# A change to a kernel

A Trainium2 kernel in raw Bass. Each change is traced through the code before it is run; then its result is given, and at the end why.

## The inputs

The reference program's inputs, by name, type and shape:

~~~text
x: float32 [8, 256, 1024]
ctx_4096: float32 [8, 256, 1024]
mask_1x1xSxS2_bk0: bool [1, 1, 256, 256]
g_xattn: float32 [1]
g_ffn: float32 [1]
L0_xattn_Wq: float32 [1024, 4096]
L0_xattn_Wk: float32 [1024, 1024]
L0_xattn_Wv: float32 [1024, 1024]
L0_xattn_Wo: float32 [4096, 1024]
L0_ffn_W_base: float32 [1024, 1024]
L0_ffn_b_base: float32 [1024]
L0_ffn_W_gate: float32 [8, 1024]
L0_ffn_W_thr: float32 [1, 1024]
L0_ffn_b_thr: float32 [1]
L0_ffn_A: float32 [8, 16, 1024]
L0_ffn_B: float32 [8, 1024, 16]
~~~

## The kernel

This version passes the check below. Parts that the changes do not touch are left out, as marked.

~~~python
import concourse.bass as bass
from concourse import mybir
from contextlib import ExitStack
F32 = mybir.dt.float32
F32R = mybir.dt.float32r
F16 = mybir.dt.float16
U8 = mybir.dt.uint8
ALU = mybir.AluOpType
ACT = mybir.ActivationFunctionType
AX = mybir.AxisListType.X
P = 128
NB, S, D = 8, 256, 1024
HQ, HK, DH = 32, 8, 128
GQ = HQ // HK
ROWS = NB * S
PAIR = 2 * S
NP = ROWS // PAIR
TP = PAIR // P
DC = D // P
E, R = 8, 16
# ... lines 21 to 26 stand in the diff
WS = 64.0
QS = 4.0
# ... lines 29 to 32 left out
BS = 8.0
PAIRS_PER_HALF = 2
NIT = 2 * HK
# ... lines 36 to 41 stand in the diff
        return
    eng.wait_ge(sem, value)
def build(nc, x, ctx, mask, g_xattn, g_ffn, wq, wk, wv, wo, w_base, b_base, w_gate, w_thr, b_thr, a_dn, b_up,
          tables, out):
    x_rows = x.rearrange("b s d -> (b s) d")
    ctx_rows = ctx.rearrange("b s d -> (b s) d")
    out_rows = out.rearrange("b s d -> (b s) d")
    mask_rows = mask.rearrange("a b t s -> (a b t) s").rearrange("(k p) s -> p k s", p=P)
    k_scr = nc.dram_tensor("k_scr", (HK, NP, P, 2 * PAIR), F16, kind="Internal").ap()
    v_scr = nc.dram_tensor("v_scr", (HK, NP, P, TP * 2 * DH), F16, kind="Internal").ap()
    xn_scr = nc.dram_tensor("xn_scr", (NP, P, 2 * DC * PAIR), F16, kind="Internal").ap()
    x1_scr = nc.dram_tensor("x1_scr", (ROWS, D), F32, kind="Internal").ap()
    with ExitStack() as whole:
        def sem(name):
            return whole.enter_context(nc.semaphore(name))
        def sb(stack, name, shape, dt):
            return stack.enter_context(nc.sbuf_tensor(name, shape, dt))
        bank = [whole.enter_context(nc.psum_tensor(f"bank{i}", [P, 512], F32)) for i in range(8)]
        tab = sb(whole, "tab", [P, 2 * S + P], F32)
        cos_k, sin_k, ident = tab[:, 0:S], tab[:, S:2 * S], tab[:, 2 * S:2 * S + P]
# ... lines 62 to 64 left out
        gates = sb(whole, "gates", [P, 8], F32)
# ... lines 66 to 72 left out
        ctx_raw = sb(ph1, "ctx_raw", [P, TP, D], F32)
        x_raw = sb(ph1, "x_raw", [P, TP, D], F32)
        wv_hi = sb(ph1, "wv_hi", [P, DC, D], F16)
        wv_lo = sb(ph1, "wv_lo", [P, DC, D], F16)
        ct_hi = sb(ph1, "ct_hi", [P, DC, PAIR], F16)
        ct_lo = sb(ph1, "ct_lo", [P, DC, PAIR], F16)
        xst = sb(ph1, "xst", [P, 2, DC, PAIR], F16)
        NST1 = 3
        wst1 = sb(ph1, "wst1", [P, NST1, D], F32)
        kst = sb(ph1, "kst", [P, 2, 2, PAIR], F16)
        vst = sb(ph1, "vst", [P, HK, TP, 2, DH], F16)
        ka = sb(ph1, "ka", [P, 2, PAIR], F32)
        kb = sb(ph1, "kb", [P, PAIR], F32)
        stats = sb(ph1, "stats", [P, TP, 12], F32)
        mv = sb(ph1, "mv", [P, TP, 16], F32)
        mask_u8 = sb(ph1, "mask_u8", [P, 2, S], U8)
# ... lines 89 to 114 left out
        ph3 = ExitStack()
        wb_raw = sb(ph3, "wb_raw", [P, DC, D], F32)
        sb(ph3, "gap_wo_even", [P, 2, GQ, D], F16)
        bias_row = sb(ph3, "bias_row", [P, D], F32)
        b_raw = sb(ph3, "b_raw", [P, DC, E, R], F32)
        gsm = sb(ph3, "gsm", [P, 2, 64], F32)
        hw = sb(ph3, "hw", [P, E * R], F32)
        hwt = sb(ph3, "hwt", [P, 2, P], F16)
        stats3 = sb(ph3, "stats3", [P, 2, 12], F32)
# ... lines 124 to 139 stand in the diff
        a_raw, gt_raw = wst2[:, 0, :], wst2[:, 1, :]
# ... lines 141 to 143 left out
        tab_in = sem("tab_in")
        mask_in = sem("mask_in")
        g_in = sem("g_in")
        setup_dve = sem("setup_dve")
        ones_set = sem("ones_set")
        mask_tr = sem("mask_tr")
        tanh_g = sem("tanh_g")
        ctx_in = [sem(f"ctx_in{t}") for t in range(TP)]
        x_in = [sem(f"x_in{t}") for t in range(TP)]
# ... lines 153 to 158 left out
        tr_done = sem("tr_done")
        tr_hi = sem("tr_hi")
        tr_lo = sem("tr_lo")
# ... lines 162 to 169 left out
        v_lo = sem("v_lo")
        ln1_stat = sem("ln1_stat")
        ln1_rstd = sem("ln1_rstd")
        ln1 = sem("ln1")
        mhalf_set = sem("mhalf_set")
        k_out = [sem("k_out0"), sem("k_out1")]
        v_out = sem("v_out")
# ... lines 177 to 183 left out
        y_out = [sem("y_out0"), sem("y_out1")]
        q_done = sem("q_done")
        q_a = sem("q_a")
        q_read = sem("q_read")
# ... lines 188 to 191 left out
        tanh_done = sem("tanh_done")
# ... lines 193 to 198 left out
        den_read = sem("den_read")
# ... lines 200 to 207 left out
        y_done = [sem("y_done0"), sem("y_done1")]
        y_added = [sem("y_added0"), sem("y_added1")]
        wb_in = [sem("wb_in0"), sem("wb_in1")]
        bup_in = sem("bup_in")
        g3_in = sem("g3_in")
        b3_in = sem("b3_in")
        x1_in = [sem(f"x1_in{t}") for t in range(NX)]
        tr3_done = sem("tr3_done")
        tr3_hi = sem("tr3_hi")
        tr3_lo = sem("tr3_lo")
# ... lines 218 to 220 left out
        ln3 = sem("ln3")
# ... lines 222 to 231 left out
        ffn_done = sem("ffn_done")
# ... lines 233 to 281 stand in the diff
                    if n - NST1 < 8:
                        sp.wait_ge(wk_lo_set, n - NST1 + 1)
                    else:
                        sp.wait_ge(wv_lo_set, n - NST1 - 8 + 1)
                if n < 8:
                    src, c = wk[:, n * DH:(n + 1) * DH], DC
                else:
# ... lines 289 to 295 stand in the diff
                sp.wait_ge(k_lo, q * HK + g + 1)
                sp.dma_start(k_scr[g, q, :, :], kst[:, g % 2, :, :].rearrange("p a t -> p (a t)")
                             ).then_inc(k_out[g % 2], 16)
            def store_xn(q, more):
                sp.wait_ge(tr_lo, after_bank(q, more, "x", 7))
# ... lines 301 to 314 left out
            def pair_io(q, more_ctx):
                for g in range(HK):
                    store_k(q, g)
                    if isinstance(q, int) and q == 0 and g < TP:
                        load_first(g)
                for t in range(TP):
                    if t == TP - 1:
                        for r in range(TP):
                            sp.wait_ge(tr_done, after_bank(q, True, "x", 7))
                            sp.dma_start(x_raw[:, r, :], x_rows[bass.ds(q * PAIR + PAIR + r * P, P), :]
                                         ).then_inc(x_in[r], 16)
                    if more_ctx:
                        sp.wait_ge(tr_done, after_bank(q, True, "ctx", 2 * t + 1))
                        sp.dma_start(ctx_raw[:, t, :], ctx_rows[bass.ds(q * PAIR + 2 * PAIR + t * P, P), :]
# ... lines 329 to 345 stand in the diff
                if j < 4:
                    src = wq[2 * j * P:(2 * j + 2) * P, bass.ds(g * GQ * DH, GQ * DH)].rearrange(
                        "(c p) n -> p c n", p=P)
                    dst = wst2[:, j % 2, :].rearrange("p (c n) -> p c n", c=2)
                else:
# ... lines 351 to 356 stand in the diff
                sp.dma_start(vt[:, b, :, :, :].rearrange("p t a d -> p (t a d)"), v_scr[g, q, :, :]
                             ).then_inc(kv_in[b], 16)
            def load_xn(b, half):
                sp.dma_start(xn[:, b, :, :, :].rearrange("p a c t -> p (a c t)"),
                             xn_scr[half * PAIRS_PER_HALF + b, :, :]).then_inc(xn_in[b], 16)
# ... lines 362 to 366 left out
            def store_y(b, half):
                sp.dma_start(y_rows(x1_scr, b, half), y[:, b, :, :]).then_inc(y_out[b], 16)
            sp.wait_ge(k_done, HK * NP)
# ... lines 370 to 377 stand in the diff
            sp.wait_ge(tr_done, NTR1)
            for k in range(2):
                sp.wait_ge(k_out[k], 16 * HK * NP // 2)
# ... lines 381 to 434 left out
            with sp.Fori(HK + 1, NIT - 1) as it:
                loads(it, 1, it - HK)
            loads(NIT - 1, 1, HK - 1, last=True)
# ... lines 438 to 445 stand in the diff
            sp.dma_start(a_raw, a_dn.rearrange("e r d -> (e r) d")).then_inc(g3_in, 16)
            sp.dma_start(gt_raw[0:E, :], w_gate).then_inc(g3_in, 16)
# ... lines 448 to 480 stand in the diff
        def _(pool):
            nc.gpsimd.memset(mhalf[:, :], -0.5).then_inc(mhalf_set, 1)
            pool.wait_ge(mhalf_set, 1)
            def inverse_std(stat, rstd, n, m):
                pool.wait_ge(stat, 8 * n + 8)
                nc.gpsimd.tensor_tensor(m[:, 3:4], m[:, 2:3], mhalf[:, :], ALU.pow).then_inc(rstd, 1)
            def wv_low(n):
                f, j = divmod(n - 8, 4)
                w = wst1[:, n % NST1, :]
                cols = (slice(None), slice(2 * j, 2 * j + 2), slice(f * 512, (f + 1) * 512))
                pool.wait_ge(wv_hi_set, n - 7)
                nc.gpsimd.tensor_scalar(w, w, WS, 1.0, ALU.mult, ALU.mult).then_inc(wv_scaled, 1)
# ... lines 493 to 503 stand in the diff
                                            ).then_inc(k_lo, 1)
                    if isinstance(q, int) and q == 0:
# ... lines 506 to 514 stand in the diff
                    pool.wait_ge(exp_done, 2 * s + b + 1)
# ... lines 516 to 539 left out
            for u in range(NX):
                biased(NT - NX + u, u)
                if u < NX - 2:
# ... lines 543 to 559 stand in the diff
                if n < 8:
                    dst, c, done = wk_hi[:, :, n * DH:(n + 1) * DH], DC, wk_hi_set
                else:
# ... lines 563 to 570 stand in the diff
                    at_least(act, q_done, 8 * it if not isinstance(it, int) or it > 0 else 0)
                    dst = wq_s[par][:, 0, 2 * j:2 * j + 2, :].rearrange("p c n -> p (c n)")
# ... lines 573 to 580 left out
            def pair(q, more):
                for g in range(HK):
                    act.wait_ge(k_roped, HK * q + g + 1)
                    at_least(act, k_out[g % 2], 16 * (4 * q + g // 2))
                    nc.scalar.activation(kst[:, g % 2, 0, :], ka[:, g % 2, :], ACT.Copy).then_inc(k_hi, 1)
                    if isinstance(q, int) and q == 0:
# ... lines 587 to 593 stand in the diff
                            continue
# ... lines 595 to 604 stand in the diff
                        split_piece(v, v, 0, 0)
                    t, f = divmod(v, 2)
# ... lines 607 to 658 left out
            o_high(NSTEP - 1, PAIRS_PER_HALF - 1, GQ - 1)
            def bank3_hi(n, dst, src, scale=1.0):
# ... lines 661 to 674 stand in the diff
                    xt_high(i + 1, 1 - par)
                act.wait_ge(gmax, i + 1)
                nc.scalar.activation(gsm[:, par, 0:E], bank[6][:, E * R:E * R + E], ACT.Exp,
                                     bias=gsm[:, par, 9:10], scale=1.0 / WS).then_inc(gexp, 1)
# ... lines 679 to 691 left out
        def _(dve):
            setup = [0]
            def link(ins):
                setup[0] += 1
                ins.then_inc(setup_dve, 1)
# ... lines 697 to 718 stand in the diff
                if j < 4:
                    hi, lo = (wq_s[par][:, k, 2 * j:2 * j + 2, :].rearrange("p c n -> p (c n)") for k in range(2))
# ... lines 721 to 741 left out
            def statistics(stat, n, src, st, m):
                for k in range(2):
                    i = nc.vector.bn_stats(st[:, 6 * k:6 * k + 6], src[:, 512 * k:512 * k + 512])
                i.then_inc(stat, 1)
                groups = st.rearrange("p (g k) -> p g k", k=3)
                dve.wait_ge(stat, 8 * n + 1)
                nc.vector.tensor_reduce(m[:, 1:2], groups[:, :, 1], AX, ALU.add).then_inc(stat, 1)
                dve.wait_ge(stat, 8 * n + 2)
                nc.vector.tensor_scalar(m[:, 0:1], m[:, 1:2], 0.25, None, ALU.mult).then_inc(stat, 1)
                dve.wait_ge(stat, 8 * n + 3)
                nc.vector.tensor_scalar(m[:, 4:8], groups[:, :, 1], m[:, 0:1], None, ALU.subtract).then_inc(stat, 1)
                dve.wait_ge(stat, 8 * n + 4)
                nc.vector.scalar_tensor_tensor(m[:, 8:12], m[:, 4:8], D / 4.0, m[:, 4:8], ALU.mult, ALU.mult
                                               ).then_inc(stat, 1)
                dve.wait_ge(stat, 8 * n + 5)
                nc.vector.tensor_tensor(m[:, 12:16], m[:, 8:12], groups[:, :, 2], ALU.add).then_inc(stat, 1)
                dve.wait_ge(stat, 8 * n + 6)
                nc.vector.tensor_reduce(m[:, 1:2], m[:, 12:16], AX, ALU.add).then_inc(stat, 1)
                dve.wait_ge(stat, 8 * n + 7)
                nc.vector.tensor_scalar(m[:, 2:3], m[:, 1:2], 1.0 / D, EPS, ALU.mult, ALU.add).then_inc(stat, 1)
# ... lines 762 to 774 stand in the diff
                half = [P // 2, 2, S]
                lo, hi = slice(0, P // 2), slice(P // 2, P)
                nc.vector.tensor_tensor(ra[:, :].rearrange(two, b=2), src[:, :].rearrange(two, b=2),
# ... lines 778 to 794 left out
                q_low(0)
# ... lines 796 to 802 stand in the diff
                    rope(bank[2 + g % 2], ka[:, g % 2, :], kb, cos_k, sin_k, kr_a, kr_read, k_roped, n)
                    if isinstance(q, int) and q == 0:
                        for m in first_pieces(g):
# ... lines 806 to 822 stand in the diff
                        split_piece(v, v, 0)
                    t, f = divmod(v, 2)
                    dve.wait_ge(v_hi, 2 * TP * q + v + 1)
# ... lines 826 to 831 stand in the diff
                pair(q, True)
            pair(NP - 1, False)
# ... lines 834 to 881 left out
            steps(0, 0, first=True)
            with dve.Fori(0, NIT // 2 - 1) as j:
                steps(2 * j + 1, 1)
# ... lines 885 to 892 stand in the diff
            def bank3_lo(n, dst, hi, src, scale=1.0):
                dve.wait_ge(tr3_hi, n + 1)
                nc.vector.scalar_tensor_tensor(dst, src, scale, hi, ALU.mult, ALU.subtract).then_inc(tr3_lo, 1)
            banks = list(weight_banks())
            def banks_beside(k):
# ... lines 898 to 922 stand in the diff
                    cols = slice(512 * f, 512 * f + 512)
                    nc.vector.scalar_tensor_tensor(out_t[:, par, cols], bank[2 * par + f][:, :], gates[:, 5:6],
                                                   x1t[:, slot, cols], ALU.mult, ALU.add).then_inc(out_set, 1)
            def tile(i, u, first=False, more=1):
# ... lines 927 to 951 left out
                nc.vector.tensor_tensor(hw[:, :].rearrange("p (e r) -> p e r", e=E),
                                        bank[6][:, 0:E * R].rearrange("p (e r) -> p e r", e=E),
# ... lines 954 to 960 stand in the diff
            def sum_chain(dve, G, i):
# ... lines 962 to 979 left out
        def _(pe):
            mm = nc.tensor.matmul
            def three(dst, st_hi, st_lo, mv_hi, mv_lo, start, stop):
                mm(dst, st_hi, mv_hi, start=start, stop=False)
                mm(dst, st_hi, mv_lo, start=False, stop=False)
                return mm(dst, st_lo, mv_hi, start=False, stop=stop)
            def transpose4(done, dst, srcs):
                for k, src in enumerate(srcs):
# ... lines 988 to 1002 stand in the diff
                                                mask_f[:, k, c * P:(c + 1) * P], ident)
# ... lines 1004 to 1007 left out
            def q_part(n, qbank, par, b, h, part):
                if part == 0:
                    at_least(pe, q_read, n - 1)
                cols = slice(h * DH, (h + 1) * DH)
                for c in range(4 * part, 4 * part + 4):
                    i = three(bank[qbank][:, :], wq_s[par][:, 0, c, cols], wq_s[par][:, 1, c, cols],
                              xn[:, b, 0, c, :], xn[:, b, 1, c, :], c == 0, c == DC - 1)
                if part == 1:
                    i.then_inc(q_done, 1)
# ... lines 1017 to 1022 left out
            def pair(q, more):
                for g in range(HK):
                    if isinstance(q, int) and q == 0:
                        pe.wait_ge(wk_lo_set, g + 1)
                    if g == 0:
                        pe.wait_ge(tr_lo, DC + 16 * q)
                    at_least(pe, kr_read, HK * q + max(g - 1, 0))
                    for c in range(DC):
                        w = slice(g * DH, (g + 1) * DH)
# ... lines 1032 to 1038 stand in the diff
                    for k, (slot, kind, m) in transposes(more):
# ... lines 1040 to 1052 stand in the diff
                    if v < 2:
                        pe.wait_ge(wv_lo_set, 4 + 4 * v)
# ... lines 1055 to 1065 left out
            def av(p, pb):
                at_least(pe, o_lo, p)
                for b in range(2):
                    pe.wait_ge(p_hi, 2 * p + b + 1)
                    pe.wait_ge(p_lo, 2 * p + b + 1)
                    for k in range(2):
                        t = 2 * b + k
# ... lines 1073 to 1089 stand in the diff
                    b_now, h = divmod(u, GQ)
                    lagged = not (first and u < GQ)
                    ends = last and u == SPI - 1
# ... lines 1093 to 1107 left out
                    if not ends:
                        if nu == 0:
                            pe.wait_ge(w_lo, 8 * it + 8 + 4)
# ... lines 1111 to 1119 stand in the diff
                        if h == 0:
# ... lines 1121 to 1175 stand in the diff
                pe.wait_ge(tr3_lo, NTR3W + 2 * i + 2)
                at_least(pe, hw_set, i)
# ... lines 1178 to 1217 left out
def kernel(**inputs):
# ... lines 1219 to 1223 left out
    def give(name, a):
        arrays[name] = a
        args.append(nc.dram_tensor(name, a.shape, mybir.dt.from_np(a.dtype), kind="ExternalInput").ap())
# ... lines 1227 to 1233 left out
~~~

## The check

Each version is built for the chip and then run in the instruction-level simulator with its race detector on. The run must end, and the outputs must be finite and agree with the reference within bounds. A version can fail by a data race, a semaphore race, a deadlock, NaN or inf, wrong values, a read of memory that it has not written, or a refusal by the build. The simulator fills memory that was never written with NaN and refuses most reads of bytes that still belong to an earlier tile.

## Change 1, to the kernel above

~~~diff
--- before.py
+++ after.py
@@ -21,6 +21,7 @@
 NG = E + 1
 HGW = E * R + NG
 NT = ROWS // P
+GROUPS = (2, 0, 1, 3)
 EPS = 1e-5
 ATTN_MULT = 0.08838834764831845
 MAX_ATTN = 30.0
@@ -36,6 +37,8 @@
 SPI = PAIRS_PER_HALF * GQ
 NSTEP = NIT * SPI
 FIRST_Q = 2 * TP - 1
+FIRST_W1 = 3
+FIRST_XT = 6
 LAG = GQ
 def at_least(eng, sem, value):
     if isinstance(value, int) and value <= 0:
@@ -124,16 +127,16 @@
         mv3 = sb(ph3, "mv3", [P, 2, 16], F32)
         thr_bias = sb(ph3, "thr_bias", [P, 8], F32)
         sb(ph3, "gap_small", [P, 1600], F32)
-        NX = 4
+        NX = TP
         x1t = sb(ph3, "x1t", [P, NX, D], F32)
-        out_t = sb(ph3, "out_t", [P, 2, D], F32)
-        sb(ph3, "gap_y", [P, 2, D], F32)
+        sb(ph3, "gap_y", [P, TP, D], F32)
         ag_hi = sb(ph3, "ag_hi", [P, DC, HGW + 1], F16)
         ag_lo = sb(ph3, "ag_lo", [P, DC, HGW + 1], F16)
         bt_hi = sb(ph3, "bt_hi", [P, D], F16)
         bt_lo = sb(ph3, "bt_lo", [P, D], F16)
         sb(ph3, "gap_e", [P, 1968], F32)
-        sb(ph3, "gap_wo_odd", [P, 2, GQ, D], F16)
+        out_t = sb(ph3, "out_t", [P, 2, D], F32)
+        sb(ph3, "gap_wo_odd", [P, 2, D], F32)
         xn2 = sb(ph3, "xn2", [P, 2, D], F32)
         xt_hi = sb(ph3, "xt_hi", [P, 2, DC, P], F16)
         xt_lo = sb(ph3, "xt_lo", [P, 2, DC, P], F16)
@@ -233,49 +236,43 @@
         out_set = sem("out_set")
         out_out = [sem("out_out0"), sem("out_out1")]
         NTR1 = 2 * DC * NP
+        TR_BANKS = (0, 1, 6, 7)
         def transposes(more):
             order = []
             for v in range(2 * TP):
                 if more and v >= 2:
                     order.append((v, "ctx", v - 2))
-                order.append((v if more else v // 2, "x", v))
+                beside = range(3 * (v - 5), min(3 * (v - 4), DC)) if more else range(2 * v, min(2 * v + 2, DC))
+                order += [(v, "x", m) for m in beside if m >= 0]
             if more:
                 order += [(2 * TP, "ctx", 6), (2 * TP, "ctx", 7)]
             return list(enumerate(order))
         def first_pieces(g):
             return [range(3, 5), range(5, 7), range(7, 9), range(9, 11), range(11, 13), range(13, 14), range(14, 15),
                     range(15, 16)][g]
-        def norm_slots(q):
-            first = isinstance(q, int) and q == 0
-            return [(3 + t if first else 2 * t, t) for t in range(TP)]
         def after_bank(q, more, kind, which):
             return DC + 16 * q + 1 + [k for k, (_, a, b) in transposes(more) if (a, b) == (kind, which)][0]
         NTR3W = 2 * DC + DC + 2
+        W_BANKS = (2, 3, 0, 1)
         def weight_banks():
             n = 0
             for f in range(2):
                 for c in range(DC):
                     yield (n, wb_hi[:, c, f * 512:(f + 1) * 512], wb_lo[:, c, f * 512:(f + 1) * 512],
-                           bank[n % 2][:, :], WS)
+                           bank[W_BANKS[n % 4]][:, :], WS)
                     n += 1
             for c in range(DC):
-                yield n, ag_hi[:, c, 0:HGW], ag_lo[:, c, 0:HGW], bank[n % 2][:, 0:HGW], WS
+                yield n, ag_hi[:, c, 0:HGW], ag_lo[:, c, 0:HGW], bank[W_BANKS[n % 4]][:, 0:HGW], WS
                 n += 1
             for f in range(2):
                 yield (n, bt_hi[:, f * 512:(f + 1) * 512], bt_lo[:, f * 512:(f + 1) * 512],
-                       bank[n % 2][:, :], BS)
+                       bank[W_BANKS[n % 4]][:, :], BS)
                 n += 1
         def beside(k):
-            return range(3 * k + 3, min(3 * k + 6, NTR3W))
+            return range(4 * k + 4, min(4 * k + 8, NTR3W))
         block = whole.enter_context(nc.Block())
         @block.sync
         def _(sp):
-            sp.dma_start(tab[:, :], tables).then_inc(tab_in, 16)
-            for t in range(TP):
-                sp.dma_start(ctx_raw[:, t, :], ctx_rows[t * P:(t + 1) * P, :]).then_inc(ctx_in[t], 16)
-            sp.dma_start(mask_u8[:, :, :], mask_rows).then_inc(mask_in, 16)
-            sp.dma_start(gates[:, 0:1], g_xattn.partition_broadcast(P)).then_inc(g_in, 16)
-            sp.dma_start(gates[:, 1:2], g_ffn.partition_broadcast(P)).then_inc(g_in, 16)
             def load_w(n):
                 f, j = divmod(n % 8, 4)
                 if n >= NST1:
@@ -289,7 +286,19 @@
                     src, c = wv[2 * j * P:(2 * j + 2) * P, f * 512:(f + 1) * 512], 2
                 sp.dma_start(wst1[:, n % NST1, :].rearrange("p (c n) -> p c n", c=c),
                              src.rearrange("(c p) n -> p c n", p=P)).then_inc(wst1_in[n % NST1], 16)
-            for n in range(8):
+            sp.dma_start(tab[:, :], tables).then_inc(tab_in, 16)
+            def load_ctx(tiles):
+                for t in tiles:
+                    sp.dma_start(ctx_raw[:, t, :], ctx_rows[t * P:(t + 1) * P, :]).then_inc(ctx_in[t], 16)
+            load_ctx(range(2))
+            load_w(0)
+            load_ctx(range(2, TP))
+            load_w(1)
+            load_w(2)
+            sp.dma_start(mask_u8[:, :, :], mask_rows).then_inc(mask_in, 16)
+            sp.dma_start(gates[:, 0:1], g_xattn.partition_broadcast(P)).then_inc(g_in, 16)
+            sp.dma_start(gates[:, 1:2], g_ffn.partition_broadcast(P)).then_inc(g_in, 16)
+            for n in range(3, 8):
                 load_w(n)
             def store_k(q, g):
                 sp.wait_ge(k_hi, q * HK + g + 1)
@@ -329,17 +338,6 @@
                                      ).then_inc(ctx_in[t], 16)
                 store_xn(q, True)
                 store_v(q)
-            pair_io(0, True)
-            with sp.Fori(1, NP - 2) as q:
-                pair_io(q, True)
-            pair_io(NP - 2, False)
-            for g in range(HK):
-                store_k(NP - 1, g)
-            sp.wait_ge(v_out, 16 * (NP - 1))
-            def store_v_tile(t):
-                sp.wait_ge(v_lo, (NP - 1) * 2 * TP + 2 * (t + 1))
-                sp.dma_start(v_scr[:, NP - 1, :, t * 2 * DH:(t + 1) * 2 * DH].rearrange("g p n -> p g n"),
-                             vst[:, :, t, :, :].rearrange("p g a d -> p g (a d)")).then_inc(v_out, 16)
             def load_piece(n_first, n, g):
                 j = n_first
                 at_least(sp, w_lo, n - 1)
@@ -351,6 +349,19 @@
                     src = wo[bass.ds(g * GQ * DH + (j - 4) * DH, P), :]
                     dst = wst2[:, j % 2, :]
                 sp.dma_start(dst, src).then_inc(wst2_in[j % 2], 16)
+            pair_io(0, True)
+            with sp.Fori(1, NP - 2) as q:
+                pair_io(q, True)
+            pair_io(NP - 2, False)
+            for g in range(HK):
+                if g >= HK - 2:
+                    load_piece(g - HK + 2, g - HK + 2, 0)
+                store_k(NP - 1, g)
+            sp.wait_ge(v_out, 16 * (NP - 1))
+            def store_v_tile(t):
+                sp.wait_ge(v_lo, (NP - 1) * 2 * TP + 2 * (t + 1))
+                sp.dma_start(v_scr[:, NP - 1, :, t * 2 * DH:(t + 1) * 2 * DH].rearrange("g p n -> p g n"),
+                             vst[:, :, t, :, :].rearrange("p g a d -> p g (a d)")).then_inc(v_out, 16)
             def load_kv(b, g, half):
                 q = half * PAIRS_PER_HALF + b
                 sp.dma_start(kt[:, b, :, :].rearrange("p a t -> p (a t)"), k_scr[g, q, :, :]).then_inc(kv_in[b], 16)
@@ -370,8 +381,7 @@
             sp.wait_ge(xn_out, 32)
             for b in range(PAIRS_PER_HALF):
                 load_xn(b, 0)
-                for j in range(2 * b, 2 * b + 2):
-                    load_piece(j, j, 0)
+                load_piece(2 + b, 2 + b, 0)
             store_v_tile(0)
             load_piece(4, 4, 0)
             store_xn(NP - 1, False)
@@ -438,8 +448,6 @@
             def load_base(f):
                 for o in range(4 * f, 4 * f + 4):
                     sp.dma_start(wb_raw[:, o, :], w_base[o * P:(o + 1) * P, :]).then_inc(wb_in[f], 16)
-            def load_x1(i, slot):
-                sp.dma_start(x1t[:, slot, :], x1_scr[bass.ds(i * P, P), :]).then_inc(x1_in[slot], 16)
             sp.wait_ge(w_lo, 8 * NIT)
             sp.wait_ge(q_done, NSTEP - GQ)
             load_base(0)
@@ -448,33 +456,26 @@
             sp.dma_start(gt_raw[E:NG, :], w_thr).then_inc(g3_in, 16)
             sp.wait_ge(q_done, NSTEP)
             load_base(1)
-            for k in range(2):
-                sp.wait_ge(y_added[k], NSTEP - LAG)
-            store_y(0, 1)
             sp.wait_ge(av_done, NSTEP)
             b_by_o = b_up.rearrange("e (k p) r -> k p e r", p=P)
             for o in range(DC):
                 sp.dma_start(b_raw[:, o, :, :], b_by_o[o, :, :, :]).then_inc(bup_in, 16)
             sp.dma_start(bias_row[:, :], b_base.partition_broadcast(P)).then_inc(b3_in, 16)
             sp.dma_start(thr_bias[:, 0:1], b_thr.partition_broadcast(P)).then_inc(b3_in, 16)
-            sp.wait_ge(y_out[0], 32)
-            for i in range(NX):
-                load_x1(i, i)
             for k in range(2):
                 sp.wait_ge(y_added[k], NSTEP)
             store_y(1, 1)
-            sp.wait_ge(y_out[1], 32)
-            def rows_io(i, u, more):
-                if more:
-                    sp.wait_ge(out_set, 2 * i + 2)
-                    load_x1(i + NX, u)
+            def rows_io(i, u, row, next_row):
                 sp.wait_ge(out_set, 2 * i + 2)
-                sp.dma_start(out_rows[bass.ds(i * P, P), :], out_t[:, u % 2, :]).then_inc(out_out[u % 2], 16)
-            with sp.Fori(0, NT // NX - 1) as j:
+                if next_row is not None:
+                    sp.dma_start(x1t[:, u, :], x1_scr[next_row * P:(next_row + 1) * P, :]).then_inc(x1_in[u], 16)
+                sp.dma_start(out_rows[row * P:(row + 1) * P, :], out_t[:, u % 2, :]).then_inc(out_out[u % 2], 16)
+            for k, group in enumerate(GROUPS):
+                if k == len(GROUPS) - 2:
+                    sp.wait_ge(y_out[1], 32)
                 for u in range(NX):
-                    rows_io(j * NX + u, u, True)
-            for u in range(NX):
-                rows_io(NT - NX + u, u, False)
+                    rows_io(k * NX + u, u, group * NX + u,
+                            GROUPS[k + 1] * NX + u if k + 1 < len(GROUPS) else None)
             for k in range(2):
                 sp.wait_ge(out_out[k], 16 * NT // 2)
         @block.gpsimd
@@ -493,11 +494,10 @@
                 pool.wait_ge(wv_scaled, n - 7)
                 nc.gpsimd.tensor_tensor(wv_lo[cols], w.rearrange("p (c n) -> p c n", c=2), wv_hi[cols], ALU.subtract
                                         ).then_inc(wv_lo_set, 1)
-            def pair(q):
+            def pair(q, more):
                 for g in range(HK):
-                    for slot, t in norm_slots(q):
-                        if slot == g:
-                            inverse_std(ln1_stat, ln1_rstd, TP * q + t, mv[:, t, :])
+                    if not more and g % 2 == 0:
+                        inverse_std(ln1_stat, ln1_rstd, TP * q + g // 2, mv[:, g // 2, :])
                     pool.wait_ge(k_hi, HK * q + g + 1)
                     at_least(pool, k_out[g % 2], 16 * (4 * q + g // 2))
                     nc.gpsimd.tensor_tensor(kst[:, g % 2, 1, :], ka[:, g % 2, :], kst[:, g % 2, 0, :], ALU.subtract
@@ -506,9 +506,13 @@
                         for n in first_pieces(g):
                             if n >= 8:
                                 wv_low(n)
-            pair(0)
-            with pool.Fori(1, NP) as q:
-                pair(q)
+                if more:
+                    for t in range(TP):
+                        inverse_std(ln1_stat, ln1_rstd, TP * q + t, mv[:, t, :])
+            pair(0, True)
+            with pool.Fori(1, NP - 1) as q:
+                pair(q, True)
+            pair(NP - 1, False)
             pool.wait_ge(setup_dve, 11)
             def step(s):
                 for b in range(2):
@@ -543,17 +547,12 @@
                     inverse_std(ln3_stat, ln3_rstd, NT - NX + u + 2, mv3[:, u % 2, :])
         @block.scalar
         def _(act):
-            act.wait_ge(g_in, 32)
-            nc.scalar.activation(gates[:, 2:4], gates[:, 0:2], ACT.Tanh).then_inc(tanh_g, 1)
-            def bank_hi(n, par, dst):
-                act.wait_ge(tr_done, n + 1)
-                src = bank[par][:, :]
+            def bank_hi(first, n, dst):
+                act.wait_ge(tr_done, first + n + 1)
+                src = bank[TR_BANKS[n % 4]][:, :]
                 if len(dst.shape) == 3:
                     src = src.rearrange("p (a b) -> p a b", a=dst.shape[1])
                 nc.scalar.activation(dst, src, ACT.Copy).then_inc(tr_hi, 1)
-            for m in range(DC):
-                t, f = divmod(m, 2)
-                bank_hi(m, m % 2, ct_hi[:, 4 * f:4 * f + 4, t * P:(t + 1) * P])
             def split_w1(n):
                 f, j = divmod(n % 8, 4)
                 act.wait_ge(wst1_in[n % NST1], 16 * (n // NST1 + 1))
@@ -563,8 +562,15 @@
                     dst, c, done = wv_hi[:, 2 * j:2 * j + 2, f * 512:(f + 1) * 512], 2, wv_hi_set
                 nc.scalar.activation(dst, wst1[:, n % NST1, :].rearrange("p (c n) -> p c n", c=c),
                                      ACT.Copy, scale=WS).then_inc(done, 1)
-            for n in range(NST1):
+            for m in range(DC):
+                t, f = divmod(m, 2)
+                bank_hi(0, m, ct_hi[:, 4 * f:4 * f + 4, t * P:(t + 1) * P])
+                if m == FIRST_W1:
+                    split_w1(0)
+            for n in range(1, NST1):
                 split_w1(n)
+            act.wait_ge(g_in, 32)
+            nc.scalar.activation(gates[:, 2:4], gates[:, 0:2], ACT.Tanh).then_inc(tanh_g, 1)
             def split_piece(n, j, par, it):
                 act.wait_ge(wst2_in[j % 2], 16 * (n // 2 + 1))
                 if j < 4:
@@ -587,7 +593,7 @@
                         for n in first_pieces(g):
                             split_w1(n)
                 for v in range(2 * TP + 1):
-                    if not more and v == FIRST_Q + 1:
+                    if not more and v == FIRST_Q:
                         q_high(0)
                     for k, (slot, kind, m) in transposes(more):
                         if slot != v:
@@ -595,10 +601,10 @@
                         t, f = divmod(m, 2)
                         if kind == "ctx":
                             act.wait_ge(v_done, 2 * TP * q + 2 * (t + 1))
-                            bank_hi(DC + 16 * q + k, k % 2, ct_hi[:, 4 * f:4 * f + 4, t * P:(t + 1) * P])
+                            bank_hi(DC + 16 * q, k, ct_hi[:, 4 * f:4 * f + 4, t * P:(t + 1) * P])
                         else:
                             at_least(act, xn_out, 16 * q)
-                            bank_hi(DC + 16 * q + k, k % 2, xst[:, 0, m, :])
+                            bank_hi(DC + 16 * q, k, xst[:, 0, m, :])
                     if v == 2 * TP:
                         continue
                     if not more:
@@ -661,14 +667,14 @@
                 act.wait_ge(tr3_done, n + 1)
                 nc.scalar.activation(dst, src, ACT.Copy, scale=scale).then_inc(tr3_hi, 1)
             act.wait_ge(q_done, NSTEP)
-            for n, dst, _, src, scale in weight_banks():
-                bank3_hi(n, dst, src, scale)
             def xt_high(i, par):
                 for f in range(2):
                     at_least(act, hg_done, i - 1)
                     at_least(act, ffn_done, 2 * i - 2)
                     bank3_hi(NTR3W + 2 * i + f, xt_hi[:, par, 4 * f:4 * f + 4, :],
                              bank[4 + f][:, :].rearrange("p (c t) -> p c t", c=4))
+            for n, dst, _, src, scale in weight_banks():
+                bank3_hi(n, dst, src, scale)
             xt_high(0, 0)
             def tile(i, par, more):
                 if more:
@@ -697,22 +703,24 @@
                 dve.wait_ge(setup_dve, setup[0])
             link(nc.vector.memset(ones_w[:, :], 1.0))
             nc.vector.tensor_scalar(ones_r[:, :], ones_w[:, :], 1.0 / PS, None, ALU.mult).then_inc(ones_set, 1)
-            def bank_lo(n, par, dst, hi):
-                dve.wait_ge(tr_hi, n + 1)
-                src = bank[par][:, :]
+            def bank_lo(first, n, dst, hi):
+                dve.wait_ge(tr_hi, first + n + 1)
+                src = bank[TR_BANKS[n % 4]][:, :]
                 if len(dst.shape) == 3:
                     src = src.rearrange("p (a b) -> p a b", a=dst.shape[1])
                 nc.vector.tensor_tensor(dst, src, hi, ALU.subtract).then_inc(tr_lo, 1)
-            for m in range(DC):
-                t, f = divmod(m, 2)
-                cols = (slice(None), slice(4 * f, 4 * f + 4), slice(t * P, (t + 1) * P))
-                bank_lo(m, m % 2, ct_lo[cols], ct_hi[cols])
             def wk_low(n):
                 dve.wait_ge(wk_hi_set, n + 1)
                 cols = (slice(None), slice(None), slice(n * DH, (n + 1) * DH))
                 nc.vector.scalar_tensor_tensor(wk_lo[cols], wst1[:, n % NST1, :].rearrange("p (c n) -> p c n", c=DC),
                                                WS, wk_hi[cols], ALU.mult, ALU.subtract).then_inc(wk_lo_set, 1)
-            for n in range(NST1):
+            for m in range(DC):
+                t, f = divmod(m, 2)
+                cols = (slice(None), slice(4 * f, 4 * f + 4), slice(t * P, (t + 1) * P))
+                bank_lo(0, m, ct_lo[cols], ct_hi[cols])
+                if m == FIRST_W1:
+                    wk_low(0)
+            for n in range(1, NST1):
                 wk_low(n)
             def split_piece(n, j, par):
                 dve.wait_ge(w_hi, n + 1)
@@ -762,13 +770,11 @@
             def normalise(rstd, done, n, src, dst, m):
                 dve.wait_ge(rstd, n + 1)
                 nc.vector.tensor_scalar(dst, src, m[:, 0:1], m[:, 3:4], ALU.subtract, ALU.mult).then_inc(done, 1)
-            def norm_x(q, g):
-                for slot, t in norm_slots(q):
-                    if slot == g:
-                        dve.wait_ge(x_in[t], 16 * (q + 1))
-                        statistics(ln1_stat, TP * q + t, x_raw[:, t, :], stats[:, t, :], mv[:, t, :])
-                    if slot == g - 1:
-                        normalise(ln1_rstd, ln1, TP * q + t, x_raw[:, t, :], x_raw[:, t, :], mv[:, t, :])
+            def x_statistics(q, t):
+                dve.wait_ge(x_in[t], 16 * (q + 1))
+                statistics(ln1_stat, TP * q + t, x_raw[:, t, :], stats[:, t, :], mv[:, t, :])
+            def x_normalise(q, t):
+                normalise(ln1_rstd, ln1, TP * q + t, x_raw[:, t, :], x_raw[:, t, :], mv[:, t, :])
             def rope(src, ra, rb, cos, sin, a_set, b_set, summed, n):
                 two = "p (b t) -> p b t"
                 wide = [P, 2, S]
@@ -796,7 +802,11 @@
             def pair(q, more):
                 for g in range(HK):
                     n = HK * q + g
-                    norm_x(q, g)
+                    if not more:
+                        if g % 2 == 0:
+                            x_statistics(q, g // 2)
+                        else:
+                            x_normalise(q, g // 2)
                     dve.wait_ge(k_done, n + 1)
                     at_least(dve, k_lo, HK * q + g - 1)
                     at_least(dve, k_roped, n)
@@ -806,17 +816,19 @@
                             if m < 8:
                                 wk_low(m)
                 for v in range(2 * TP + 1):
-                    if not more and v == FIRST_Q + 1:
+                    if not more and v == FIRST_Q:
                         first_q()
+                    if more and v < TP:
+                        x_statistics(q, v)
                     for k, (slot, kind, m) in transposes(more):
                         if slot != v:
                             continue
                         t, f = divmod(m, 2)
                         cols = (slice(None), slice(4 * f, 4 * f + 4), slice(t * P, (t + 1) * P))
                         if kind == "ctx":
-                            bank_lo(DC + 16 * q + k, k % 2, ct_lo[cols], ct_hi[cols])
+                            bank_lo(DC + 16 * q, k, ct_lo[cols], ct_hi[cols])
                         else:
-                            bank_lo(DC + 16 * q + k, k % 2, xst[:, 1, m, :], xst[:, 0, m, :])
+                            bank_lo(DC + 16 * q, k, xst[:, 1, m, :], xst[:, 0, m, :])
                     if v == 2 * TP:
                         continue
                     if not more:
@@ -826,6 +838,8 @@
                     nc.vector.scalar_tensor_tensor(
                         vst[:, 4 * f:4 * f + 4, t, 1, :], bank[4 + v % 2][:, :].rearrange("p (g d) -> p g d", g=4),
                         VS / WS, vst[:, 4 * f:4 * f + 4, t, 0, :], ALU.mult, ALU.subtract).then_inc(v_lo, 1)
+                    if more and v < TP:
+                        x_normalise(q, v)
             pair(0, True)
             masks_and_gates()
             with dve.Fori(1, NP - 1) as q:
@@ -885,8 +899,9 @@
                 steps(2 * j + 2, 0)
             steps(NIT - 1, 1, last=True)
             o_low(NSTEP - 1, PAIRS_PER_HALF - 1, GQ - 1)
-            def norm_tile(i, slot, par):
-                dve.wait_ge(x1_in[slot], 16 * (i // NX + 1))
+            def norm_tile(i, slot, par, x1_loads=0):
+                if not (isinstance(i, int) and i < NX):
+                    dve.wait_ge(x1_in[slot], 16 * x1_loads)
                 at_least(dve, tr3_done, NTR3W + 2 * (i - 1) if not (isinstance(i, int) and i < 2) else 0)
                 statistics(ln3_stat, i, x1t[:, slot, :], stats3[:, par, :], mv3[:, par, :])
                 normalise(ln3_rstd, ln3, i, x1t[:, slot, :], xn2[:, par, :], mv3[:, par, :])
@@ -898,25 +913,27 @@
                 for i in beside(k):
                     n, hi, lo, src, scale = banks[i]
                     bank3_lo(n, lo, hi, src, scale)
+            def xt_low(i, par):
+                for f in range(2):
+                    bank3_lo(NTR3W + 2 * i + f, xt_lo[:, par, 4 * f:4 * f + 4, :], xt_hi[:, par, 4 * f:4 * f + 4, :],
+                             bank[4 + f][:, :].rearrange("p (c t) -> p c t", c=4))
             banks_beside(-1)
+            for k in range(2):
+                dve.wait_ge(y_added[k], NSTEP - LAG)
             for t in range(TP):
                 for k in range(2):
                     add_y(NSTEP + t, PAIRS_PER_HALF - 1, t, k, 1)
                     banks_beside(2 * t + k)
-                if t >= 2:
-                    norm_tile(t - 2, t - 2, t - 2)
+                    if 2 * t + k == FIRST_XT:
+                        xt_low(0, 0)
+                if t < 2:
+                    norm_tile(t, t, t)
             dve.wait_ge(b3_in, 32)
             nc.vector.tensor_scalar(bias_row[:, :], bias_row[:, :], gates[:, 3:4], None, ALU.mult
                                     ).then_inc(bias_set, 1)
             nc.vector.tensor_scalar(thr_bias[:, 1:2], thr_bias[:, 0:1], 0.5, None, ALU.mult).then_inc(bias_set, 1)
-            def xt_low(i, par):
-                for f in range(2):
-                    bank3_lo(NTR3W + 2 * i + f, xt_lo[:, par, 4 * f:4 * f + 4, :], xt_hi[:, par, 4 * f:4 * f + 4, :],
-                             bank[4 + f][:, :].rearrange("p (c t) -> p c t", c=4))
-            xt_low(0, 0)
             def output(i, slot, par):
                 at_least(dve, out_out[par], 16 * (i // 2))
-                dve.wait_ge(y_out[1], 32)
                 dve.wait_ge(x1_biased, i + 1)
                 for f in range(2):
                     dve.wait_ge(ffn_done, 2 * i + f + 1)
@@ -954,7 +971,7 @@
                                         G[:, 40:48].unsqueeze(2).broadcast_to([P, E, R]), ALU.mult
                                         ).then_inc(hw_set, 1)
                 if more >= 2:
-                    norm_tile(i + 2, (u + 2) % NX, par)
+                    norm_tile(i + 2, (u + 2) % NX, par, (i + 2) // NX)
                 dve.wait_ge(hwt_hi, i + 1)
                 nc.vector.tensor_tensor(hwt[:, 1, :], bank[7][:, 0:P], hwt[:, 0, :], ALU.subtract
                                         ).then_inc(hwt_lo, 1)
@@ -988,15 +1005,16 @@
                     i = nc.tensor.transpose(dst[:, k * P:(k + 1) * P], src, ident)
                 i.then_inc(done, 1)
             pe.wait_ge(tab_in, 16)
-            def ctx_bank(n, par, t, f):
-                at_least(pe, tr_lo, n - 1)
-                transpose4(tr_done, bank[par], [ctx_raw[:, t, (4 * f + k) * P:(4 * f + k + 1) * P] for k in range(4)])
+            def ctx_bank(first, n, t, f):
+                at_least(pe, tr_lo, first + n - 3)
+                transpose4(tr_done, bank[TR_BANKS[n % 4]], [ctx_raw[:, t, (4 * f + k) * P:(4 * f + k + 1) * P] for k in range(4)])
             for m in range(DC):
                 t, f = divmod(m, 2)
                 pe.wait_ge(ctx_in[t], 16)
-                ctx_bank(m, m % 2, t, f)
+                ctx_bank(0, m, t, f)
             def mask_banks():
                 pe.wait_ge(setup_dve, 10)
+                pe.wait_ge(tr_lo, DC + 16)
                 for c in range(2):
                     for k in range(2):
                         i = nc.tensor.transpose(bank[6][:, c * S + k * P:c * S + (k + 1) * P],
@@ -1032,7 +1050,8 @@
                         i = three(bank[2 + g % 2][:, :], wk_hi[:, c, w], wk_lo[:, c, w], ct_hi[:, c, :],
                                   ct_lo[:, c, :], c == 0, c == DC - 1)
                     i.then_inc(k_done, 1)
-                pe.wait_ge(ln1, TP * (q + 1))
+                if not (isinstance(q, int) and q == 0):
+                    pe.wait_ge(setup_dve, 13)
                 for v in range(2 * TP + 1):
                     if not more and v == FIRST_Q:
                         first_q()
@@ -1040,13 +1059,13 @@
                         if slot != v:
                             continue
                         t, f = divmod(m, 2)
-                        n = DC + 16 * q + k
                         if kind == "ctx":
                             pe.wait_ge(ctx_in[t], 16 * (q + 2))
-                            ctx_bank(n, k % 2, t, f)
+                            ctx_bank(DC + 16 * q, k, t, f)
                         else:
-                            pe.wait_ge(tr_lo, n - 1)
-                            transpose4(tr_done, bank[k % 2], [x_raw[:, t, m * P:(m + 1) * P] for t in range(TP)])
+                            pe.wait_ge(tr_lo, DC + 16 * q + k - 3)
+                            pe.wait_ge(ln1, TP * (q + 1))
+                            transpose4(tr_done, bank[TR_BANKS[k % 4]], [x_raw[:, t, m * P:(m + 1) * P] for t in range(TP)])
                     if v == 2 * TP:
                         continue
                     t, f = divmod(v, 2)
@@ -1073,17 +1092,40 @@
                         i = three(bank[5][:, b * S:(b + 1) * S], vt[:, pb, t, 0, :], vt[:, pb, t, 1, :],
                                   w_s[:, 0, b, k, :], w_s[:, 1, b, k, :], k == 0, k == 1)
                 i.then_inc(av_done, 1)
-            def wo_part(s, ob, par, t, k):
-                at_least(pe, y_added[k], s - LAG)
+            def wo_part(s, ob, par, t, k, heads=range(GQ)):
+                if heads[0] == 0:
+                    at_least(pe, y_added[k], s - LAG)
                 rows, cols = slice(t * P, (t + 1) * P), slice(512 * k, 512 * k + 512)
-                for h in range(GQ):
+                for h in heads:
                     i = three(bank[6 + k][:, :], o_s[:, ob, h, 0, rows], o_s[:, ob, h, 1, rows],
                               wo_s[par][:, 0, h, cols], wo_s[par][:, 1, h, cols], h == 0, h == GQ - 1)
-                i.then_inc(y_done[k], 1)
+                if heads[-1] == GQ - 1:
+                    i.then_inc(y_done[k], 1)
             pe.wait_ge(tr_lo, NTR1)
-            pe.wait_ge(v_lo, 2 * TP * NP)
-            pe.wait_ge(setup_dve, 13)
-            pe.wait_ge(ones_set, 1)
+            def banks_beside(j):
+                for n in beside(j):
+                    if n == 0:
+                        pe.wait_ge(q_read, NSTEP)
+                    if n == 2:
+                        pe.wait_ge(tanh_done, 2 * NSTEP)
+                    at_least(pe, tr3_lo, n - 3)
+                    b = bank[W_BANKS[n % 4]]
+                    if n < 2 * DC:
+                        f, c = divmod(n, DC)
+                        if c == 0:
+                            pe.wait_ge(wb_in[f], 16 * 4)
+                        transpose4(tr3_done, b, [wb_raw[:, 4 * f + k, c * P:(c + 1) * P] for k in range(4)])
+                    elif n < 3 * DC:
+                        c = n - 2 * DC
+                        pe.wait_ge(g3_in, 16 * 3)
+                        nc.tensor.transpose(b[:, 0:P], a_raw[:, c * P:(c + 1) * P], ident)
+                        nc.tensor.transpose(b[:, P:HGW], gt_raw[0:NG, c * P:(c + 1) * P], ident[0:NG, 0:NG]
+                                            ).then_inc(tr3_done, 1)
+                    else:
+                        f = n - 3 * DC
+                        pe.wait_ge(bup_in, 16 * DC)
+                        transpose4(tr3_done, b,
+                                   [b_raw[:, 4 * f + k, :, :].rearrange("p e r -> p (e r)") for k in range(4)])
             def steps(it, par, first=False, last=False):
                 for u in range(SPI):
                     s = SPI * it + u
@@ -1111,9 +1153,11 @@
                         if nh == 0:
                             pe.wait_ge(xn_in[nb], 16 * (1 + ((it + 1) // HK if nu == 0 else it // HK)))
                         q_part(s + 1, 2 + nu % 2, npar, nb, nh, 0)
+                    if not lagged:
+                        q_part(s + 1, 2 + nu % 2, npar, nb, nh, 1)
                     if not (first and u == 0):
                         av(s - 1, ((u - 1) % SPI) // GQ)
-                    if not ends:
+                    if lagged and not ends:
                         q_part(s + 1, 2 + nu % 2, npar, nb, nh, 1)
                     wpar = par if b_now == 1 else 1 - par
                     if lagged:
@@ -1121,55 +1165,39 @@
                             pe.wait_ge(w_lo, 8 * (it + 1) if b_now == 1 else 8 * it)
                             pe.wait_ge(o_lo, s)
                         wo_part(s, 1 - b_now, wpar, h, 0)
+                        wo_part(s, 1 - b_now, wpar, h, 1, range(1))
+                    if first and u == 0:
+                        pe.wait_ge(v_lo, 2 * TP * NP)
+                        pe.wait_ge(ones_set, 1)
+                    if ends:
+                        banks_beside(-1)
                     at_least(pe, den_read, s)
                     pe.wait_ge(esum_lo, s + 1)
                     for k in range(2):
                         i = mm(bank[4][:, :], ones_r[:, :], esum_r[:, k, :], start=k == 0, stop=k == 1)
                     i.then_inc(den_done, 1)
                     if lagged:
-                        wo_part(s, 1 - b_now, wpar, h, 1)
+                        wo_part(s, 1 - b_now, wpar, h, 1, range(1, GQ))
             steps(0, 0, first=True)
             with pe.Fori(0, NIT // 2 - 1) as j:
                 steps(2 * j + 1, 1)
                 steps(2 * j + 2, 0)
             steps(NIT - 1, 1, last=True)
             av(NSTEP - 1, PAIRS_PER_HALF - 1)
-            def free3(n):
-                at_least(pe, tr3_lo, n - 1)
-            def banks_beside(j):
-                for n in beside(j):
-                    free3(n)
-                    b = bank[n % 2]
-                    if n < 2 * DC:
-                        f, c = divmod(n, DC)
-                        if c == 0:
-                            pe.wait_ge(wb_in[f], 16 * 4)
-                        transpose4(tr3_done, b, [wb_raw[:, 4 * f + k, c * P:(c + 1) * P] for k in range(4)])
-                    elif n < 3 * DC:
-                        c = n - 2 * DC
-                        pe.wait_ge(g3_in, 16 * 3)
-                        nc.tensor.transpose(b[:, 0:P], a_raw[:, c * P:(c + 1) * P], ident)
-                        nc.tensor.transpose(b[:, P:HGW], gt_raw[0:NG, c * P:(c + 1) * P], ident[0:NG, 0:NG]
-                                            ).then_inc(tr3_done, 1)
-                    else:
-                        f = n - 3 * DC
-                        pe.wait_ge(bup_in, 16 * DC)
-                        transpose4(tr3_done, b,
-                                   [b_raw[:, 4 * f + k, :, :].rearrange("p e r -> p (e r)") for k in range(4)])
-            pe.wait_ge(tanh_done, 2 * NSTEP)
-            banks_beside(-1)
+            def xt_banks(i, par):
+                pe.wait_ge(ln3, i + 1)
+                at_least(pe, tr3_lo, NTR3W + 2 * i if not (isinstance(i, int) and i == 0) else 0)
+                for f in range(2):
+                    transpose4(tr3_done, bank[4 + f], [xn2[:, par, (4 * f + k) * P:(4 * f + k + 1) * P]
+                                                       for k in range(4)])
             pe.wait_ge(o_lo, NSTEP)
             for t in range(TP):
                 for k in range(2):
                     wo_part(NSTEP + t, PAIRS_PER_HALF - 1, 1, t, k)
                     banks_beside(2 * t + k)
-            def xt_banks(i, par):
-                pe.wait_ge(ln3, i + 1)
-                for f in range(2):
-                    free3(NTR3W + 2 * i + f)
-                    transpose4(tr3_done, bank[4 + f], [xn2[:, par, (4 * f + k) * P:(4 * f + k + 1) * P]
-                                                       for k in range(4)])
-            xt_banks(0, 0)
+                    if 2 * t + k == FIRST_XT:
+                        pe.wait_ge(den_read, NSTEP)
+                        xt_banks(0, 0)
             pe.wait_ge(y_added[0], NSTEP)
             pe.wait_ge(y_added[1], NSTEP)
             def tile(i, par, more):
~~~

### Trace

1. Hunks in order.
   - `GROUPS`, `FIRST_W1`, `FIRST_XT`: new constants.
   - ph3: `out_t` moves into the odd wo space; `gap_y` grows.
   - `TR_BANKS`, `W_BANKS`: four banks each, instead of banks 0 and 1. `transposes` and `beside` are rescheduled.
   - SP: start loads reordered, pieces 0 and 1 loaded earlier, `store_y(0, 1)` and the first x1 loads removed, output rows follow `GROUPS`.
   - Pool, ACT, DVE: layer norm moves to new slots, `split_w1(0)` and `wk_low(0)` move into the first transposes, the first q moves to slot 7.
   - PE: waits move, `wo_part` is split by heads, weight transposes start in the last step, `xt_banks(0, 0)` runs after index 6.

2. Transpose order. With `more`, x covers m = 0..2 at v=5, 3..5 at v=6 and 6, 7 at v=7; for v<5, `if m >= 0` leaves none. ctx takes v=2..7 and two entries at v=8. That is 16 entries, or 8 for the last pair (two at each of v=0..3). Total 8 + 3·16 + 8 = 64 = `NTR1`. PE, ACT, DVE and `after_bank` use the same list.

3. Are four banks reused safely? Entry n takes `TR_BANKS[n % 4]`, last used by n-4, and needs `tr_lo` of first+n-3, which is the wait written. Groups of 8 and 16 keep the rotation across pairs. ACT's read precedes DVE's through `tr_hi`. Bank 6 also takes the masks: `mask_banks` waits `tr_lo, DC + 16`, and later pairs wait `setup_dve, 13`, the count formerly waited for before phase 2. K uses banks 2 and 3, V uses 4 and 5.

4. Layer norm cycle. In a `more` pair, DVE does statistics at v=0..3 and normalises after `v_lo`; Pool supplies rstd after its eight K pieces; PE waits `ln1` only from v=5. In the last pair, Pool's inverse 0 stands before its `k_hi` wait at g=0, DVE normalises at g=1, and rope 1 follows. No cycle.

5. Start loads. ACT's `split_w1(0)` follows entry 3, and SP loads w 0 after ctx tiles 0 and 1. Entries 0..3 use tiles 0 and 1 only. `load_w(3)` needs `wk_lo_set` 1, which DVE gives after entry 3. The gates DMA precedes `load_w(3)`, so ACT's `g_in, 32` is met.

6. Early pieces. `load_piece(0,...)` and `(1,...)` now precede `k_done, HK * NP`. Their slots are first used and `at_least(sp, w_lo, n - 1)` skips. Piece 2 waits `w_lo` 1, given at v=0. Whether wst2 shares bytes with a live phase 1 buffer lies in lines that are left out. The same holds for the q buffers now written by DVE at slot 7 instead of 8. Nothing printed shows an overlap.

7. First attention steps. `v_lo` is now waited for after `q_part` for step 1 in bank 3. Did K's last read of bank 3 finish? PE has waited `tr_lo, NTR1`; those DVE writes come after rope g=7, and the Trainium skill's PSUM page calls VectorE's queue strict FIFO. Banks 4 and 5 come later: den follows the `v_lo` wait at u=0, and av starts at u=1.

8. Split `wo_part`. Head 0 of k=1 runs before den, heads 1..3 after. Bank 7's group stays open while den opens bank 4; `first_mm` clears only its own bank, as the PSUM page says. `y_done[1]` still fires once. The earlier `y_added[1]` wait needs the previous step's add. DVE's step body is left out, but DVE awaits `y_added` of NSTEP-LAG before its tail, so the adds belong to the steps.

9. Weight transposes. `beside(-1)` gives 0..3, and k=0..5 gives 4..25, so NTR3W = 26 is complete before `FIRST_XT` 6. n=0 waits `q_read, NSTEP` for banks 2 and 3, n=2 waits `tanh_done` for banks 0 and 1, and `tr3_lo` n-3 matches the rotation. n=0..3 need no ACT tail work, so den of the last step is not held up by o_high. ACT writes wb_hi only after `o_high(NSTEP - 1, ...)`.

10. Is x1t of the first group valid without a load? Old x1t is 16 KiB, followed by out_t plus gap_y, 16 KiB. The old code guarded them by `y_out[0]` and `y_out[1]`, so they match y[:, 0] and y[:, 1]. Group 2 is half 1, b=0: exactly the data left in y[:, 0]. DVE waits `y_added[k], NSTEP - LAG` before reading it. out_t no longer touches y[:, 1], so dropping the `y_out[1]` wait in `output` is sound. Its new bytes are odd wo, and `ffn_done` comes after PE's last `wo_part`.

11. Rows. i=0..3 writes rows 8..11 and loads 0..3; i=4..7 writes 0..3 and loads 4..7; i=8..11 waits `y_out[1], 32`, then loads 12..15. `x1_loads` is (i+2)//4 = 1, 2, 3, matching three loads per slot. The half 0 stores to x1_scr must have ended before y was overwritten; `y_added` NSTEP carries that order to SP. Pool's `biased` body is left out; it must follow the normalise in any case, but its exact wait is not shown.

12. Early `xt_banks(0, 0)`. Bank 4 is guarded by `den_read, NSTEP`, bank 5 by `o_lo, NSTEP`. `ln3` 1 comes after t=0 on DVE, with Pool's help. ACT reaches xt_high after all 26 weights; DVE's `xt_low` stands at the same index. Tile 1's wait, NTR3W + 2, is met by that `xt_low`. Could xt_hi or xt_lo share bytes with o_s, still read by the last `wo_part`? xn2, xt_hi and xt_lo total 16 KiB and so would o_s, which is uncomfortable, but its address is in left-out lines. This stays open, not shown.

13. Weighing. Every printed count, bank rotation and row map closes. The riskiest new access is the unloaded read of x1t from y[:, 0], closed by `dve.wait_ge(y_added[k], NSTEP - LAG)`. What remains is a possible race by hidden overlap at xt_hi, wst2 or the q buffers. The forecast is a pass, with a data race as the main alternative.

Verdict before the run: it passes the check (chance of passing: 62 in 100).

### Result

The version read memory that it had not written, or went out of bounds.

~~~text
RuntimeError: Attempt to read data for sbuf tensor x1t (id: 65) accessed memory that's potentially conflicting with
  - y (line 61, 
~~~

## Trying a fix

The message, cut after `y (line 61, `, refuses a read through `x1t` of bytes that belong to `y`. The change drops the first four loads of `x1t`, and `norm_tile` skips `x1_in` for i < NX. So `norm_tile(0, 0, 0)` hands `x1t[:, 0, :]` to `statistics` while the DVE adds have written those bytes only through `y[:, 0]`. The data and the order are right; the name is not. A repair must let every reader of the first group use the tensor that wrote it. Pool's left-out `biased` likely reads `x1t` too, so patching `norm_tile` and `output` alone is not enough. Making `x1t` the view `y[:, 0, :, :]` covers all readers and the later loads. A gap of 4 * 1024 * 4 bytes keeps every other address.

~~~diff
--- before.py
+++ after.py
@@ -129,5 +129,5 @@
         sb(ph3, "gap_small", [P, 1600], F32)
         NX = TP
-        x1t = sb(ph3, "x1t", [P, NX, D], F32)
+        sb(ph3, "gap_x1t", [P, NX, D], F32)
         sb(ph3, "gap_y", [P, TP, D], F32)
         ag_hi = sb(ph3, "ag_hi", [P, DC, HGW + 1], F16)
@@ -145,4 +145,5 @@
         wb_lo = wo_even[:, :, :, :].rearrange("p a h n -> p (a h n)").rearrange("p (c n) -> p c n", c=DC)
         ph3.close()
+        x1t = y[:, 0, :, :]
         tab_in = sem("tab_in")
         mask_in = sem("mask_in")
~~~

Writes and reads of the first group now go through `y`, so the refusal ends; later groups are loaded and read through the same view. The gap holds 16 KiB as before, so the space total stays. The view assumes that `y` is F32 with four dimensions, as `store_y` suggests, and that left-out users only index `x1t`. The larger risk is a hidden race: `xt_hi` and `xt_lo`, written earlier now, may share bytes with `o_s`. A pass is somewhat more likely. Chance of passing: 68 in 100.

The patched version passed the check.

The run confirms that the refusal is gone and that the hidden overlap feared at `xt_hi` and `xt_lo` raised no race; it was not run on a chip. If the old `x1t` started where `y` did, every address is unchanged: the patch only quiets the check by a renaming, adds no order and gives up nothing. That Pool's `biased` reads `x1t`, and that `y` is F32, were guesses at left-out lines; `biased` was not tested alone.

## Why change 1 failed

The check states the rule: most reads of bytes that still belong to an earlier tile are refused. It makes no exception for right data or right order. Before the change the loads under the later name took the bytes over first. An SBUF operand, per the Trainium skill's SBUF page, is a start address with steps and counts, no tensor name; if the addresses match, a chip would read the right bytes without the repair.

The trace in hindsight. Step 10 found the access and closed it wrongly. It asked "Is x1t of the first group valid without a load?" and answered from byte overlap and the `y_added[k], NSTEP - LAG` wait, which settles contents and order. Ownership was never tested, although the check names it. After `load_x1` was removed, no printed instruction writes `x1t` before `norm_tile(0, ...)`; the remaining `x1_in` loads in `rows_io` wait for `out_set`. Step 13 then named this very read the riskiest and closed it with the same wait.

Step 9's bank counts do recount: 4 + 6·4 = 28, cut to `NTR3W` = 26 at k=5. Step 13's alternative, a race by hidden overlap, did not show in the run of the patched version.

To carry over. When a change deletes the load of a buffer that is overlaid on another and relies on the old data, check under which tensor name those bytes were last written: this simulator refuses most reads of them under the new name even if address and order are right.
